# A change to a kernel

A Trainium2 kernel in raw Bass. Each change is traced through the code before it is run; then its result is given, and at the end why.

## The inputs

From the reference program:

~~~python
kernel_name = 'mk_sandwich_d1_jaxref_r8_3c449b'
_drawn_inputs = setup_inputs
def setup_inputs(seed: int=0):
    np.random.seed(seed)
    _w = jnp.asarray
    def _L0_attn_setup():
        import jax, jax.numpy as jnp
        import numpy as np
        DIM = 128
        N_HEADS = 16
        N_KV = 4
        HEAD_DIM = DIM // N_HEADS
        GROUP = N_HEADS // N_KV
        KV_DIM = N_KV * HEAD_DIM
        B, S = (2, 256)
        key = jax.random.key(seed)
        ks = jax.random.split(key, 5)
        scale = 1.0 / np.sqrt(DIM)
        return {'x': jax.random.normal(ks[0], (B, S, DIM), dtype=jnp.float32), 'W_qkv': jax.random.normal(ks[1], (DIM, DIM + 2 * KV_DIM), dtype=jnp.float32) * scale, 'b_qkv': jnp.zeros((DIM + 2 * KV_DIM,), dtype=jnp.float32), 'W_out': jax.random.normal(ks[2], (DIM, DIM), dtype=jnp.float32) * scale, 'b_out': jnp.zeros((DIM,), dtype=jnp.float32)}
    _L0_attn_in = _L0_attn_setup()
    def _L0_ffn_setup():
        import jax, jax.numpy as jnp
        import numpy as np
        THRESH_FACTOR = 0.7
        def ternary_quantize(w):
            delta = THRESH_FACTOR * jnp.mean(jnp.abs(w))
            return jnp.where(w > delta, 1.0, jnp.where(w < -delta, -1.0, 0.0)).astype(w.dtype)
        key = jax.random.key(seed)
        k1, k2, k3 = jax.random.split(key, 3)
        B, S, D_IN, D_OUT = (8, 512, 128, 128)
        inp = {'input': jax.random.normal(k1, (B, S, D_IN), dtype=jnp.float32), 'weight': jax.random.normal(k2, (D_OUT, D_IN), dtype=jnp.float32) * (1.0 / np.sqrt(D_IN)), 'alpha': jnp.ones((1,), dtype=jnp.float32), 'bias': jax.random.normal(k3, (D_OUT,), dtype=jnp.float32) * (1.0 / np.sqrt(D_IN))}
        return inp
    _L0_ffn_in = _L0_ffn_setup()
    _d = {'L0_attn_x': _L0_attn_in['x'], 'L0_attn_W_qkv': _L0_attn_in['W_qkv'], 'L0_attn_b_qkv': _L0_attn_in['b_qkv'], 'L0_attn_W_out': _L0_attn_in['W_out'], 'L0_attn_b_out': _L0_attn_in['b_out'], 'L0_ffn_weight': _L0_ffn_in['weight'], 'L0_ffn_alpha': _L0_ffn_in['alpha'], 'L0_ffn_bias': _L0_ffn_in['bias']}
    _x0 = _d['L0_attn_x']
    _d['L0_attn_x'] = jax.random.normal(jax.random.fold_in(jax.random.key(seed), 1), (32, 256, 128), dtype=_x0.dtype)
    del _x0
    return _d
def setup_inputs(seed=0):
    import zlib
    import numpy as np
    out = dict(_drawn_inputs(seed))
    spreads = {'L0_attn_b_qkv': (0.0, 0.1), 'L0_attn_b_out': (0.0, 0.1)}
    factors = {'L0_ffn_bias': 8.0}
    for name, (base, spread) in spreads.items():
        noise = np.random.default_rng([zlib.crc32(name.encode()), seed]).standard_normal(out[name].shape)
        drawn = base * np.exp(spread * noise) if base else spread * noise
        out[name] = jnp.asarray(drawn.astype(out[name].dtype))
    for name, factor in factors.items():
        out[name] = (out[name] * factor).astype(out[name].dtype)
    return out
~~~

## The kernel

This version passes the check below. Parts that the changes do not touch are left out, as marked.

~~~python
from contextlib import ExitStack
import concourse.bass as bass
from concourse import mybir
F32 = mybir.dt.float32
BF16 = mybir.dt.bfloat16
ALU = mybir.AluOpType
ACT = mybir.ActivationFunctionType
AX_X = mybir.AxisListType.X
B, S, D = 32, 256, 128
NH, NKV, HD = 16, 4, 8
G = NH // NKV
NLO = 2
BL = 64
NB = S // BL
TT = S // 128
# ... lines 16 to 29 stand in the diff
    def on(self, lag):
        return 0 <= self.t0 - lag < B
    def b(self, lag):
        return self.t0 - lag
    def n(self, lag, per, more=0):
        v = per * (self.t0 - lag) + more
        return v if self.it is None else self.it * (RING * per) + v
    def group(self, first):
        v = (self.t0 - first) // GRP
        return v if self.it is None else self.it + v
def run_steps(eng, step):
    for t in range(FIRST):
        step(Step(t))
    with eng.Fori(0, LOOPS) as it:
        for j in range(RING):
# ... lines 45 to 54 stand in the diff
        def psum(name, shape):
            return ctx.enter_context(nc.psum_tensor(name, shape, F32))
        def sem(name):
            return ctx.enter_context(nc.semaphore(name))
        wq_sb = sb("wq_sb", [D, 128], F32)
        wk_sb = sb("wk_sb", [D, 128], F32)
        wv_sb = sb("wv_sb", [D, 32], F32)
# ... lines 62 to 79 stand in the diff
        wneg = sb("wneg", [D, D], F32)
        wsum = sb("wsum", [D, 1], F32)
        delta = sb("delta", [D, 2], F32)
        weff = sb("weff", [D, D], F32)
        X = sb("X", [128, B * TT, D], F32)
        xn1 = sb("xn1", [128, TT, D], F32)
        xn1T = sb("xn1T", [128, S], F32)
        QK = sb("QK", [128, 2, S], F32)
# ... lines 88 to 104 stand in the diff
        A2 = sb("A2", [128, TT, D], F32)
        xn3 = sb("xn3", [128, TT, D], F32)
        xn3T = sb("xn3T", [128, S], F32)
        F1 = sb("F1", [128, TT, D], F32)
        F2 = sb("F2", [128, TT, D], F32)
        stats = [sb(f"stats{i}", [128, TT, 6], F32) for i in range(4)]
        mv = [sb(f"mv{i}", [128, TT, 2], F32) for i in range(4)]
        vareps = [sb(f"vareps{i}", [128, TT], F32) for i in range(4)]
        mhalf = sb("mhalf", [128, TT], F32)
        rstd = [sb(f"rstd{i}", [128, TT], F32) for i in range(4)]
        ps_st = [psum(f"ps_st{i}", [128, 2, 512]) for i in range(2)]
        ps_mx = [psum(f"ps_mx{i}", [128, 512]) for i in range(2)]
        ps_y = psum("ps_y", [128, NLO, S])
        ps_w = psum("ps_w", [128, 512])
        s_const = sem("s_const")
        s_passed = sem("s_passed")
        s_x = sem("s_x")
# ... lines 122 to 127 stand in the diff
        s_ln = [sem(f"s_ln{i}") for i in range(4)]
        s_rstd = [sem(f"s_rstd{i}") for i in range(4)]
        s_xn1 = sem("s_xn1")
        s_xt_ps = sem("s_xt_ps")
        s_xt = sem("s_xt")
# ... lines 133 to 139 stand in the diff
        s_p2 = sem("s_p2")
        s_p3 = sem("s_p3")
        s_kp = sem("s_kp")
        s_stack = [sem(f"s_stack{i}") for i in range(2)]
        s_mx_ps = sem("s_mx_ps")
        s_mx = sem("s_mx")
        s_mp = sem("s_mp")
        s_mt_ps = sem("s_mt_ps")
        s_mt = sem("s_mt")
        s_mrow = sem("s_mrow")
        s_st_ps = sem("s_st_ps")
        s_exp = sem("s_exp")
        s_pv = sem("s_pv")
# ... lines 153 to 158 stand in the diff
        s_a1 = sem("s_a1")
        s_a2 = sem("s_a2")
        s_x1 = sem("s_x1")
        s_xn3 = sem("s_xn3")
        s_x3_ps = sem("s_x3_ps")
        s_x3 = sem("s_x3")
        s_ff_ps = sem("s_ff_ps")
# ... lines 166 to 179 stand in the diff
            for back in range(1, (FFN + 1) * len(ORDER)):
                ago, k = -((at - back) // len(ORDER)), (at - back) % len(ORDER)
                lag, freed = WORK[ORDER[k]]
                if 0 <= s.t0 - ago - lag < B:
                    per = 2 if freed is s_qk else 1
                    return freed, s.n(lag, per, per * (1 - ago))
            return None, 0
        def settle(eng):
            eng.sem_inc(s_passed, 1)
        block = ctx.enter_context(nc.Block())
        @block.sync
        def _(sp):
            xv = x.rearrange("(n b) (j p) d -> n p (b j) d", b=GRP, p=128)
            ov = out.rearrange("(n b) (j p) d -> n p (b j) d", b=GRP, p=128)
            def rows(g):
                return X[:, bass.ds(g * (GRP * TT), GRP * TT), :]
            def load(g):
                sp.dma_start(rows(g), xv[bass.ds(g, 1)].rearrange("n p r d -> (n p) r d")).then_inc(s_x, 16)
# ... lines 198 to 224 stand in the diff
                    if b >= RING:
                        sp.wait_ge(s_st_ps, s.n(PROJ, CHUNKS, CHUNKS * (1 - RING)))
                    sp.dma_start(q[MAXROW:MAXROW + 2, :, :], zrow[:, :]).then_inc(s_stack[i], 16)
                    sp.wait_ge(s_p1, s.n(PROJ, 1, 1))
                    for c in (0, 1, 2):
                        sp.dma_start(q[8 * c:8 * c + 8, :, :], part1[i][:, 0, :]).then_inc(s_stack[i], 16)
                    sp.wait_ge(s_p2, s.n(PROJ, 1, 1))
                    for c in (3, 4):
# ... lines 233 to 243 stand in the diff
                    sp.dma_start(ov[bass.ds(g, 1)].rearrange("n p r d -> (n p) r d"), rows(g)).then_inc(s_store, 16)
            run_steps(sp, step)
# ... lines 246 to 256 stand in the diff
                gp.wait_ge(s_ln[k], s.n(lag, 3, 3))
                if s.b(lag) >= 1:
                    gp.wait_ge((s_xn1, s_a2, s_xn3, s_f2)[k], s.n(lag, 1))
# ... lines 260 to 281 stand in the diff
                                     ALU.subtract).then_inc(s_p3, 1)
                inverse(s, OUT, 1)
                if s.on(OUT):
                    xs = X[:, bass.ds(s.n(OUT, TT), TT), :]
                    gp.wait_ge(s_a2, s.n(OUT, 1, 1))
                    settle(gp)
# ... lines 288 to 293 stand in the diff
                    settle(gp)
                    gp.tensor_tensor(xs, xs, F2[:], ALU.add).then_inc(s_fin, 1)
            run_steps(gp, step)
        @block.scalar
        def _(act):
            def exp(s, n):
                if not s.on(ATT):
                    return
                banks = ST_CHUNKS[n][2]
                act.wait_ge(s_st_ps, s.n(ATT, CHUNKS, n + 1))
                if s.b(ATT) * CHUNKS + n >= 2:
                    act.wait_ge(s_pv, s.n(ATT, CHUNKS, n - 1))
                nc.scalar.activation(PT[n % 2][:, 0:512 * banks],
                                     ps_st[n % 2][:, 0:banks, :].rearrange("p a c -> p (a c)"),
                                     ACT.Exp, scale=SCALE).then_inc(s_exp, 1)
            def step(s):
# ... lines 310 to 328 stand in the diff
                        act.wait_ge(s_ff_ps, s.n(FFN, 1))
                    nc.scalar.copy(xn3T[:], ps_w[:, 0:S]).then_inc(s_x3, 1)
                exp(s, 1)
                if s.on(PROJ):
                    act.wait_ge(s_qk_ps, s.n(PROJ, 1, 1))
                    if s.b(PROJ) >= 1:
                        act.wait_ge(s_r1, s.n(PROJ, 1))
                    nc.scalar.activation(QK[:, 0, :], ps_w[:, 0:S], ACT.Identity, bias=bq_sb[:, 0:1]).then_inc(s_qk, 1)
                    nc.scalar.activation(QK[:, 1, :], ps_w[:, S:2 * S], ACT.Identity,
                                         bias=bk_sb[:, 0:1]).then_inc(s_qk, 1)
                for n in range(2, CHUNKS):
                    exp(s, n)
            act.wait_ge(s_const, CONST)
            run_steps(act, step)
        @block.vector
# ... lines 344 to 382 stand in the diff
            dve.wait_ge(s_wchain, 4)
            nc.vector.tensor_scalar(delta[:, 1:2], delta[:, 0:1], -1.0, None, ALU.mult).then_inc(s_wchain, 1)
            dve.wait_ge(s_wchain, 5)
            nc.vector.tensor_scalar(wabs[:], wf_sb[:], delta[:, 0:1], None, ALU.is_gt).then_inc(s_wchain, 1)
            nc.vector.tensor_scalar(wneg[:], wf_sb[:], delta[:, 1:2], None, ALU.is_lt).then_inc(s_wchain, 1)
            dve.wait_ge(s_wchain, 7)
# ... lines 389 to 394 stand in the diff
                last.then_inc(s_ln[k], 1)
                dve.wait_ge(s_ln[k], s.n(lag, 3, 1))
                if s.b(lag) >= 1:
                    dve.wait_ge((s_xn1, s_a2, s_xn3, s_f2)[k], s.n(lag, 1))
                settle(dve)
                for j in range(TT):
                    last = nc.vector.bn_aggr(mv[k][:, j, :], stats[k][:, j, :])
                last.then_inc(s_ln[k], 1)
                dve.wait_ge(s_ln[k], s.n(lag, 3, 2))
                nc.vector.tensor_scalar(vareps[k][:], mv[k][:, :, 1], EPS, None, ALU.add).then_inc(s_ln[k], 1)
            def norm(s, lag, k, src, dst, done):
                dve.wait_ge(s_rstd[k], s.n(lag, 1, 1))
                for j in range(TT):
                    last = nc.vector.tensor_scalar(dst[:, j, :], src(j), mv[k][:, j, 0:1], rstd[k][:, j:j + 1],
                                                   ALU.subtract, ALU.mult)
                last.then_inc(done, 1)
            def x_tile(s, lag):
                return lambda j: X[:, bass.ds(s.n(lag, TT, j), 1), :].rearrange("p a d -> p (a d)")
# ... lines 413 to 429 stand in the diff
                if s.on(TURN):
# ... lines 431 to 437 stand in the diff
                if s.on(PROJ):
                    if s.t0 % GRP == 0:
                        dve.wait_ge(s_x, (s.group(0) + 1) * 16)
                    spread(s, PROJ, 0, x_tile(s, PROJ))
                maxima(s, 0)
                if s.on(PROJ):
# ... lines 444 to 454 stand in the diff
                        b2 = s.b(PROJ) // 2
                        dve.wait_ge(s_stack[i], b2 * STACK if s.it is None else s.it * (2 * STACK) + b2 * STACK)
                    nc.vector.tensor_copy(part1[i][:], QK[:]).then_inc(s_p1, 1)
                maxima(s, 3)
# ... lines 459 to 472 stand in the diff
                maxima(s, 5)
                maxima(s, 6)
                if s.on(OUT):
                    dve.wait_ge(s_op_ps, s.n(OUT, 1, 1))
                    if s.b(OUT) >= 1:
                        dve.wait_ge(s_a2, s.n(OUT, 1))
                    nc.vector.tensor_tensor(A1[:], ps_w[:, 0:S].rearrange("p (j d) -> p j d", j=TT), bo_sb[:],
                                            ALU.add).then_inc(s_a1, 1)
                    dve.wait_ge(s_a1, s.n(OUT, 1, 1))
                    spread(s, OUT, 1, lambda j: A1[:, j, :])
                maxima(s, 7)
                if s.on(OUT):
                    if s.b(OUT) >= 1:
                        dve.wait_ge(s_x1, s.n(OUT, 1))
                    norm(s, OUT, 1, lambda j: A1[:, j, :], A2, s_a2)
                if s.on(PROJ):
# ... lines 489 to 497 stand in the diff
                    dve.wait_ge(s_x1, s.n(OUT, 1, 1))
                    spread(s, OUT, 2, x_tile(s, OUT))
                if s.on(FFN):
                    dve.wait_ge(s_ff_ps, s.n(FFN, 1, 1))
                    if s.b(FFN) >= 1:
                        dve.wait_ge(s_f2, s.n(FFN, 1))
                    nc.vector.tensor_tensor(F1[:], ps_w[:, 0:S].rearrange("p (j d) -> p j d", j=TT), bf_sb[:],
                                            ALU.add).then_inc(s_f1, 1)
                    dve.wait_ge(s_f1, s.n(FFN, 1, 1))
                    spread(s, FFN, 3, lambda j: F1[:, j, :])
# ... lines 508 to 512 left out
                if s.on(FFN):
                    if s.b(FFN) >= 1:
                        dve.wait_ge(s_fin, s.n(FFN, 1))
                    norm(s, FFN, 3, lambda j: F1[:, j, :], F2, s_f2)
            run_steps(dve, step)
# ... lines 518 to 527 stand in the diff
                    pe.wait_ge(sm, v)
            def st(s, n):
# ... lines 530 to 611 stand in the diff
                pv(s, 0)
                if s.on(PROJ):
                    pe.wait_ge(s_xn1, s.n(PROJ, 1, 1))
                    take(s, "x1")
                    for j in range(TT):
                        last = pe.transpose(ps_w[:, 128 * j:128 * j + 128], xn1[:, j, :], id_sb[:])
                    last.then_inc(s_xt_ps, 1)
                mx(s, 2)
                if s.on(FFN):
                    pe.wait_ge(s_xn3, s.n(FFN, 1, 1))
                    take(s, "x3")
                    for j in range(TT):
                        last = pe.transpose(ps_w[:, 128 * j:128 * j + 128], xn3[:, j, :], id_sb[:])
                    last.then_inc(s_x3_ps, 1)
                st(s, 2)
                pv(s, 1)
                if s.on(PROJ):
                    pe.wait_ge(s_xt, s.n(PROJ, 1, 1))
                    take(s, "qk")
                    pe.matmul(ps_w[:, 0:S], wq_sb[:], xn1T[:], start=True, stop=True)
                    pe.matmul(ps_w[:, S:2 * S], wk_sb[:], xn1T[:], start=True, stop=True).then_inc(s_qk_ps, 1)
                mx(s, 3)
                mx(s, 4)
                st(s, 3)
                pv(s, 2)
                if s.on(PROJ):
                    take(s, "v")
# ... lines 639 to 645 stand in the diff
                mx(s, 6)
                st(s, 4)
                pv(s, 3)
                if s.on(OUT):
                    pe.wait_ge(s_yn, s.n(OUT, 1, 1))
                    take(s, "op")
                    for j in range(TT):
                        for lo in range(NLO):
                            last = pe.matmul(ps_w[:, D * j:D * j + D], yn[:, lo, 128 * j:128 * j + 128],
                                             wo_sb[:, lo, :], start=(lo == 0), stop=(lo == NLO - 1))
                    last.then_inc(s_op_ps, 1)
# ... lines 657 to 659 left out
                if s.on(FFN):
                    pe.wait_ge(s_x3, s.n(FFN, 1, 1))
                    take(s, "ff")
                    for j in range(TT):
                        last = pe.matmul(ps_w[:, D * j:D * j + D], xn3T[:, 128 * j:128 * j + 128], weff[:],
                                         start=True, stop=True)
                    last.then_inc(s_ff_ps, 1)
# ... lines 667 to 670 left out
def kernel(**inputs):
    import numpy as np
    import concourse.bacc as bacc
    from concourse.bass_utils import run_bass_kernel_spmd
    f = np.float32
    w_qkv = np.ascontiguousarray(inputs["L0_attn_W_qkv"])
    b_qkv = np.ascontiguousarray(inputs["L0_attn_b_qkv"])
    wq = w_qkv[:, :128].reshape(D, NH, HD).transpose(0, 2, 1).reshape(D, 128)
    bq = b_qkv[:128].reshape(NH, HD).T.reshape(128, 1)
# ... lines 680 to 713 stand in the diff
    got = run_bass_kernel_spmd(nc, [arrays], core_ids=[0])
    return got.results[0]["out"]
~~~

## The check

Each version is built for the chip and then run in the instruction-level simulator with its race detector on. The run must end, and the outputs must be finite and agree with the reference within bounds. A version can fail by a data race, a semaphore race, a deadlock, NaN or inf, wrong values, a read of memory that it has not written, or a refusal by the build. The simulator fills memory that was never written with NaN and refuses most reads of bytes that still belong to an earlier tile. The race detector takes semaphore waits and drains, with what follows from them, as order. Queue order serves between TensorE's matmuls and transposes, except in the row-tile case below; on another engine it does not order a compute instruction's write after an earlier compute instruction's read, whatever the distance. It also counts as data races, when nothing orders them, two engines on one PSUM bank and 32-partition quadrant, reads included; two matmuls from different row tiles of one tiling mode into one bank and quadrant; and two Pool instructions in which different Q7 cores both read or both write the same 16 partitions, the cores being counted from each operand's start partition. A wait on an engine's compute instruction covers its earlier compute instructions. Most reads of SBUF or PSUM bytes last written under another tensor's name are refused, padding included.

## Change 1, to the kernel above

~~~diff
--- before.py
+++ after.py
@@ -16,14 +16,15 @@
 EPS = 1e-5
 SCALE = HD ** -0.5
 BIG = 1.0e30
+SLOT = G * BL
 MAXROW = 6 * HD
 RING = 4
 GRP = 4
 CHUNKS = 6
 BANKS = 10
-PROJ, MAX, TURN, ATT, OUT, FFN = range(6)
+PROJ, MAX, TURN, ATT, DIV, OUT, FFN = range(7)
 STEPS = B + FFN
-FIRST, LOOPS = 6, 6
+FIRST, LOOPS = 7, 6
 class Step:
     def __init__(self, t0, it=None):
         self.t0, self.it = t0, it
@@ -45,10 +46,14 @@
             step(Step(FIRST + j, it))
     for t in range(FIRST + RING * LOOPS, STEPS):
         step(Step(t))
-ST_CHUNKS = [(lo, blocks, banks) for lo in range(NLO) for blocks, banks in (((0,), 2), ((1, 3), 2), ((2,), 1))]
-MX_BANKS = [(lo, g, n, blocks) for lo in range(NLO)
-            for g, n, blocks in ((0, 2, (3,)), (2, 2, (3,)), (0, 2, (2, 0)), (2, 2, (2, 0)), (0, 4, (1,)))]
-def build(nc, x, wq, wk, wv, wo, bq, bk, bv, bo, wf, alpha, bf, ident, qmask, kmask, vmask, densel, out):
+ST_CHUNKS = [(lo, mats, banks) for lo in range(NLO) for mats, banks in (
+    ([(0, True, 0, 1, 0), (0, False, 1, 1, 1), (0, False, 2, 2, 2)], 2),
+    ([(3, True, 3, 1, 0), (1, True, 1, 1, 1), (1, False, 2, 2, 2)], 2),
+    ([(2, True, 2, 1, 0), (2, False, 3, 1, 1)], 1))]
+PV_CHUNKS = [[(0, 0)], [(3, 0), (1, 1)], [(2, 0)]] * NLO
+MX_BANKS = [bank for kv in range(0, NKV, 2) for bank in (
+    [(kv, 3)], [(kv + 1, 3)], [(kv, 2), (kv, 0)], [(kv + 1, 2), (kv + 1, 0)], [(kv, 1), (kv + 1, 1)])]
+def build(nc, x, wq, wk, wv, wo, bq, bk, bo, wf, alpha, bf, ident, qfix, kfix, vmask, bvw, out):
     with ExitStack() as ctx:
         def sb(name, shape, dt):
             return ctx.enter_context(nc.sbuf_tensor(name, shape, dt))
@@ -62,18 +67,18 @@
         wo_sb = sb("wo_sb", [128, NLO, D], F32)
         bq_sb = sb("bq_sb", [128, 1], F32)
         bk_sb = sb("bk_sb", [128, 1], F32)
-        bv_sb = sb("bv_sb", [128, NB * NLO, 16], F32)
-        vbias = sb("vbias", [128, NB * NLO, 16], F32)
+        bv_sb = sb("bv_sb", [128, NLO, 128], F32)
         bo_sb = sb("bo_sb", [128, TT, D], F32)
         wf_sb = sb("wf_sb", [D, D], F32)
         al_sb = sb("al_sb", [128, 1], F32)
         bf_sb = sb("bf_sb", [128, TT, D], F32)
         id_sb = sb("id_sb", [128, 128], F32)
         idb = sb("idb", [128, 128], BF16)
-        qm_sb = sb("qm_sb", [128, BL], F32)
-        km_sb = sb("km_sb", [128, 2, BL], F32)
-        vm_sb = sb("vm_sb", [128, NLO * NB, 16], F32)
-        ds_sb = sb("ds_sb", [128, 2], F32)
+        qf_sb = sb("qf_sb", [128, S], F32)
+        kf_sb = sb("kf_sb", [128, 2, S], F32)
+        qfb = sb("qfb", [128, S], BF16)
+        kfb = sb("kfb", [128, 2 * S], BF16)
+        vm_sb = sb("vm_sb", [128, 2 * NLO * NB, HD], F32)
         ones = sb("ones", [128, 128], F32)
         zrow = sb("zrow", [2, NH * S], BF16)
         wabs = sb("wabs", [D, D], F32)
@@ -88,17 +93,19 @@
         part1 = [sb(f"part1_{i}", [128, 2, S], BF16) for i in range(2)]
         part2 = [sb(f"part2_{i}", [128, 2, S], BF16) for i in range(2)]
         part3 = [sb(f"part3_{i}", [128, 2, S], BF16) for i in range(2)]
-        kparts = [sb(f"kparts_{i}", [96, 2, S], BF16) for i in range(2)]
+        kparts = [sb(f"kparts_{i}", [96, S], BF16) for i in range(2)]
         rest = sb("rest", [128, 2, S], F32)
         QS = [sb(f"QS{i}", [128, NH, S], BF16) for i in range(RING)]
         KS = [sb(f"KS{i}", [128, NKV, 2, S], BF16) for i in range(RING)]
-        VB = [sb(f"VB{i}", [128, NB * NLO, 32], F32) for i in range(RING)]
-        M = [sb(f"M{i}", [128, NLO, G, NB], F32) for i in range(2)]
-        Mp = sb("Mp", [128, 2, NLO * G * NB], BF16)
-        MpT = sb("MpT", [2 * NLO * G * NB, 128], BF16)
+        VB = [sb(f"VB{i}", [128, NB * NLO * 2, 2 * HD], F32) for i in range(RING)]
+        M = [sb(f"M{i}", [128, NKV, 2, NB], F32) for i in range(2)]
+        Mp = sb("Mp", [128, 2, NKV * 2 * NB], BF16)
+        MpT = sb("MpT", [4 * NKV, 2 * S], BF16)
         PT = [sb(f"PT{i}", [128, 1024], F32) for i in range(2)]
         Y = sb("Y", [128, NLO, S], F32)
-        den = sb("den", [128, NLO, S], F32)
+        den = sb("den", [128, NLO * S // 16], F32)
+        rec = sb("rec", [128, NLO * S // 16], F32)
+        rec_dram = nc.dram_tensor("rec_dram", [8, NLO * S], F32).ap()
         rden = sb("rden", [128, NLO, S], F32)
         yn = sb("yn", [128, NLO, S], F32)
         A1 = sb("A1", [128, TT, D], F32)
@@ -122,6 +129,9 @@
         s_store = sem("s_store")
         s_setup = sem("s_setup")
         s_setg = sem("s_setg")
+        s_fix = sem("s_fix")
+        s_fixed = sem("s_fixed")
+        s_bo = sem("s_bo")
         s_wps = sem("s_wps")
         s_wchain = sem("s_wchain")
         s_weff = sem("s_weff")
@@ -133,7 +143,6 @@
         s_qk_ps = sem("s_qk_ps")
         s_qk = sem("s_qk")
         s_v_ps = sem("s_v_ps")
-        s_v = sem("s_v")
         s_vb = sem("s_vb")
         s_p1 = sem("s_p1")
         s_r1 = sem("s_r1")
@@ -153,6 +162,7 @@
         s_y = sem("s_y")
         s_den = sem("s_den")
         s_rec = sem("s_rec")
+        s_recd = sem("s_recd")
         s_shift = sem("s_shift")
         s_yn = sem("s_yn")
         s_op_ps = sem("s_op_ps")
@@ -166,14 +176,14 @@
         s_f1 = sem("s_f1")
         s_f2 = sem("s_f2")
         s_fin = sem("s_fin")
-        consts = [(wq_sb, wq), (wk_sb, wk), (wv_sb, wv), (wo_sb, wo), (bq_sb, bq), (bk_sb, bk), (bv_sb, bv),
-                  (bo_sb, bo), (wf_sb, wf), (al_sb, alpha), (bf_sb, bf), (id_sb, ident), (km_sb, kmask),
-                  (vm_sb, vmask), (ds_sb, densel), (qm_sb, qmask)]
+        consts = [(wq_sb, wq), (wk_sb, wk), (wv_sb, wv), (wo_sb, wo), (bq_sb, bq), (bk_sb, bk), (bv_sb, bvw),
+                  (bo_sb, bo), (wf_sb, wf), (al_sb, alpha), (bf_sb, bf), (id_sb, ident), (kf_sb, kfix),
+                  (vm_sb, vmask), (qf_sb, qfix)]
         CONST = 16 * len(consts)
         STACK = 16 * 10
-        SETUP = 7
+        FIXED = 16 * 2 * RING
         WORK = {"turn": (TURN, s_mt), "x1": (PROJ, s_xt), "x3": (FFN, s_x3), "qk": (PROJ, s_qk),
-                "v": (PROJ, s_v), "op": (OUT, s_a1), "ff": (FFN, s_f1)}
+                "v": (PROJ, s_vb), "op": (OUT, s_a1), "ff": (FFN, s_f1)}
         ORDER = list(WORK)
         def last_work(s, user):
             at = ORDER.index(user)
@@ -198,27 +208,29 @@
             load(0)
             for dst, src in consts:
                 sp.dma_start(dst[:], src).then_inc(s_const, 16)
-            sp.wait_ge(s_setup, SETUP)
+            sp.wait_ge(s_fix, 2)
+            for i in range(RING):
+                sp.dma_start(QS[i][MAXROW:128], qfb[MAXROW:128, :].unsqueeze(1)
+                             .broadcast_to([128 - MAXROW, NH, S])).then_inc(s_fixed, 16)
+                sp.dma_start(KS[i][MAXROW:128].rearrange("r h v s -> r h (v s)"), kfb[MAXROW:128, :].unsqueeze(1)
+                             .broadcast_to([128 - MAXROW, NKV, 2 * S])).then_inc(s_fixed, 16)
             sp.wait_ge(s_setg, 1)
-            sp.wait_ge(s_const, CONST)
+            sp.wait_ge(s_fixed, FIXED)
             def step(s):
                 if s.on(TURN):
                     sp.wait_ge(s_mt, s.n(TURN, 1, 1))
-                    q = QS[s.b(TURN) % RING]
-                    for hi in range(2):
-                        sp.dma_start(q[MAXROW:MAXROW + 2, 8 * hi:8 * hi + 8, :],
-                                     MpT[:, 64 * hi:64 * hi + 64]).then_inc(s_mrow, 16)
+                    sp.dma_start(QS[s.b(TURN) % RING][MAXROW:MAXROW + 2, :, :], MpT[:]).then_inc(s_mrow, 16)
                 if s.t0 % GRP == 3 and s.t0 < B - 1:
                     g = s.group(3 - GRP)
                     sp.wait_ge(s_x, g * 16)
                     settle(sp)
                     load(g)
-                if s.on(OUT):
-                    sp.wait_ge(s_rec, s.n(OUT, 1, 1))
-                    settle(sp)
-                    if s.b(OUT) >= 1:
-                        sp.wait_ge(s_yn, s.n(OUT, 1))
-                    sp.dma_start(rden[0:112], den[16:128]).then_inc(s_shift, 16)
+                if s.on(DIV):
+                    sp.wait_ge(s_y, s.n(DIV, 1, 1))
+                    if s.b(DIV) >= 1:
+                        settle(sp)
+                        sp.wait_ge(s_rec, s.n(DIV, 1))
+                    sp.dma_start(den[:], Y[HD:128:2 * HD].rearrange("r a s -> r (a s)")).then_inc(s_den, 16)
                 if s.on(PROJ):
                     b = s.b(PROJ)
                     q, k, i = QS[b % RING], KS[b % RING], b % 2
@@ -233,11 +245,22 @@
                         sp.dma_start(q[8 * c:8 * c + 8, :, :], part2[i][:, 0, :]).then_inc(s_stack[i], 16)
                     sp.wait_ge(s_p3, s.n(PROJ, 1, 1))
                     sp.dma_start(q[40:48, :, :], part3[i][:, 0, :]).then_inc(s_stack[i], 16)
+                if s.on(DIV):
+                    sp.wait_ge(s_rec, s.n(DIV, 1, 1))
+                    if s.b(DIV) >= 1:
+                        settle(sp)
+                        sp.wait_ge(s_yn, s.n(DIV, 1))
+                    sp.dma_start(rec_dram.rearrange("k (c n) -> (k c) n", c=16), rec[:]).then_inc(s_recd, 16)
+                    sp.wait_ge(s_recd, s.n(DIV, 16, 16))
+                    sp.dma_start(rden[:].rearrange("r a s -> r (a s)"),
+                                 rec_dram.unsqueeze(1).broadcast_to([8, 16, NLO * S])).then_inc(s_shift, 16)
+                if s.on(PROJ):
                     sp.wait_ge(s_kp, s.n(PROJ, 1, 1))
                     for r, n in ((0, 3), (24, 2), (40, 1)):
                         sp.dma_start(k[r:r + 8 * n].rearrange("r h v s -> r (h v s)"),
-                                     kparts[i][0:32 * n]).then_inc(s_stack[i], 16)
-                if s.on(FFN) and s.t0 % GRP == 0:
+                                     kparts[i][0:32 * n].unsqueeze(1).broadcast_to([32 * n, 2, S]))\
+                          .then_inc(s_stack[i], 16)
+                if s.on(FFN) and s.b(FFN) % GRP == GRP - 1:
                     g = s.group(FFN + GRP - 1)
                     sp.wait_ge(s_fin, s.n(FFN, 1, 1))
                     settle(sp)
@@ -246,11 +269,9 @@
             sp.wait_ge(s_store, 16 * (B // GRP))
         @block.gpsimd
         def _(gp):
-            gp.memset(zrow[:], 0.0)
             gp.memset(mhalf[:], -0.5)
-            for i in range(RING):
-                last = gp.memset(KS[i][0:64], 0.0)
-            gp.memset(rden[:], 1.0).then_inc(s_setg, 1)
+            gp.memset(zrow[:], 0.0).then_inc(s_setg, 1)
+            gp.wait_ge(s_setg, 1)
             def inverse(s, lag, k):
                 if not s.on(lag):
                     return
@@ -260,22 +281,11 @@
                 gp.tensor_tensor(rstd[k][:], vareps[k][:], mhalf[:], ALU.pow).then_inc(s_rstd[k], 1)
             def step(s):
                 inverse(s, PROJ, 0)
-                if s.on(OUT):
-                    gp.wait_ge(s_y, s.n(OUT, 1, 1))
-                    if s.b(OUT) >= 1:
-                        gp.wait_ge(s_shift, s.n(OUT, 16))
-                    settle(gp)
-                    gp.tensor_scalar(den[:], Y[:], ds_sb[:, 0:1], ds_sb[:, 1:2], ALU.mult, ALU.add).then_inc(s_den, 1)
                 if s.on(PROJ):
                     gp.wait_ge(s_p1, s.n(PROJ, 1, 1))
                     if s.b(PROJ) >= 1:
                         gp.wait_ge(s_p3, s.n(PROJ, 1))
                     gp.tensor_tensor(rest[:], QK[:], part1[s.b(PROJ) % 2][:], ALU.subtract).then_inc(s_r1, 1)
-                if s.on(OUT):
-                    gp.wait_ge(s_shift, s.n(OUT, 16, 16))
-                    if s.b(OUT) >= 1:
-                        gp.wait_ge(s_op_ps, s.n(OUT, 1))
-                    gp.tensor_tensor(yn[:], Y[:], rden[:], ALU.mult).then_inc(s_yn, 1)
                 if s.on(PROJ):
                     gp.wait_ge(s_p2, s.n(PROJ, 1, 1))
                     gp.tensor_tensor(part3[s.b(PROJ) % 2][:], rest[:], part2[s.b(PROJ) % 2][:],
@@ -288,6 +298,11 @@
                     gp.tensor_tensor(xs, xs, A2[:], ALU.add).then_inc(s_x1, 1)
                 inverse(s, OUT, 2)
                 inverse(s, FFN, 3)
+                if s.on(DIV):
+                    gp.wait_ge(s_shift, s.n(DIV, 16, 16))
+                    if s.b(DIV) >= 1:
+                        gp.wait_ge(s_op_ps, s.n(DIV, 1))
+                    gp.tensor_tensor(yn[:], Y[:], rden[:], ALU.mult).then_inc(s_yn, 1)
                 if s.on(FFN):
                     xs = X[:, bass.ds(s.n(FFN, TT), TT), :]
                     gp.wait_ge(s_f2, s.n(FFN, 1, 1))
@@ -310,19 +325,21 @@
                 if s.on(TURN):
                     act.wait_ge(s_mt_ps, s.n(TURN, 1, 1))
                     if s.b(TURN) >= 1:
-                        act.wait_ge(s_mrow, s.n(TURN, 32))
-                    nc.scalar.copy(MpT[:], ps_w[0:64, 0:128]).then_inc(s_mt, 1)
-                if s.on(OUT):
-                    act.wait_ge(s_pv, s.n(OUT, CHUNKS, CHUNKS))
-                    if s.b(OUT) >= 1:
-                        act.wait_ge(s_yn, s.n(OUT, 1))
+                        act.wait_ge(s_mrow, s.n(TURN, 16))
+                    nc.scalar.copy(MpT[:].rearrange("r (n i) -> r i n", i=NB),
+                                   ps_w[0:16, :].rearrange("r (i n) -> r i n", i=NB)).then_inc(s_mt, 1)
+                if s.on(DIV):
+                    act.wait_ge(s_pv, s.n(DIV, CHUNKS, CHUNKS))
+                    if s.b(DIV) >= 1:
+                        act.wait_ge(s_yn, s.n(DIV, 1))
                     nc.scalar.copy(Y[:], ps_y[:]).then_inc(s_y, 1)
                 exp(s, 0)
                 if s.on(PROJ):
                     act.wait_ge(s_xt_ps, s.n(PROJ, 1, 1))
                     if s.b(PROJ) >= 1:
                         act.wait_ge(s_v_ps, s.n(PROJ, 1))
-                    nc.scalar.copy(xn1T[:], ps_w[:, 0:S]).then_inc(s_xt, 1)
+                    nc.scalar.copy(xn1T[:].rearrange("p (n i) -> p i n", i=NB),
+                                   ps_w[:, 0:S].rearrange("p (i n) -> p i n", i=NB)).then_inc(s_xt, 1)
                 if s.on(FFN):
                     act.wait_ge(s_x3_ps, s.n(FFN, 1, 1))
                     if s.b(FFN) >= 1:
@@ -344,39 +361,21 @@
         def _(dve):
             dve.memset(ones[:], 1.0).then_inc(s_wchain, 1)
             dve.wait_ge(s_const, CONST)
+            nc.vector.tensor_copy(qfb[:], qf_sb[:]).then_inc(s_fix, 1)
+            nc.vector.tensor_copy(kfb[:], kf_sb[:].rearrange("p v s -> p (v s)")).then_inc(s_fix, 1)
             nc.vector.tensor_copy(idb[:], id_sb[:]).then_inc(s_setup, 1)
             for i in range(RING):
-                last = nc.vector.memset(QS[i][0:64], 0.0)
-            last.then_inc(s_setup, 1)
-            for i in range(RING):
-                for h in range(NH):
-                    last = nc.vector.tensor_copy(QS[i][64:128, h, :].rearrange("p (n c) -> p n c", n=NB),
-                                                 qm_sb[64:128, :].unsqueeze(1).broadcast_to([64, NB, BL]))
-            last.then_inc(s_setup, 1)
-            dve.wait_ge(s_setg, 1)
-            for i in range(RING):
-                for h in range(NKV):
-                    for v in range(2):
-                        last = nc.vector.tensor_copy(
-                            KS[i][32:128, h, v, :].rearrange("p (n c) -> p n c", n=NB)
-                            if False else KS[i][64:128, h, v, :].rearrange("p (n c) -> p n c", n=NB),
-                            km_sb[64:128, v, :].unsqueeze(1).broadcast_to([64, NB, BL]))
-            last.then_inc(s_setup, 1)
-            for i in range(RING):
-                for h in range(NKV):
-                    for v in range(2):
-                        last = nc.vector.tensor_copy(
-                            KS[i][32:64, h, v, :].rearrange("p (n c) -> p n c", n=NB),
-                            km_sb[32:64, v, :].unsqueeze(1).broadcast_to([32, NB, BL]))
-            last.then_inc(s_setup, 1)
-            for i in range(RING):
-                last = nc.vector.tensor_copy(VB[i][:, :, 16:32], vm_sb[:])
+                last = nc.vector.tensor_copy(VB[i][:, :, HD:2 * HD], vm_sb[:])
             last.then_inc(s_setup, 1)
             nc.vector.tensor_scalar(wneg[:], wf_sb[:], -1.0, None, ALU.mult).then_inc(s_wchain, 1)
             dve.wait_ge(s_wchain, 2)
             nc.vector.tensor_tensor(wabs[:], wf_sb[:], wneg[:], ALU.max).then_inc(s_wchain, 1)
             dve.wait_ge(s_wchain, 3)
             nc.vector.reduce_sum(wsum[:], wabs[:], AX_X).then_inc(s_setup, 1)
+            dve.wait_ge(s_wps, 1)
+            for j in range(TT):
+                last = nc.vector.tensor_tensor(bo_sb[:, j, :], ps_w[:, 128:256], bo_sb[:, j, :], ALU.add)
+            last.then_inc(s_bo, 1)
             dve.wait_ge(s_wps, 1)
             nc.vector.tensor_scalar(delta[:, 0:1], ps_w[:, 0:1], 1.0 / (D * D), 0.7, ALU.mult,
                                     ALU.mult).then_inc(s_wchain, 1)
@@ -389,6 +388,7 @@
             nc.vector.tensor_tensor(wneg[:], wabs[:], wneg[:], ALU.subtract).then_inc(s_wchain, 1)
             dve.wait_ge(s_wchain, 8)
             nc.vector.tensor_scalar(weff[:], wneg[:], al_sb[:, 0:1], None, ALU.mult).then_inc(s_weff, 1)
+            dve.wait_ge(s_bo, 1)
             def spread(s, lag, k, src):
                 for j in range(TT):
                     last = nc.vector.bn_stats(stats[k][:, j, :], src(j))
@@ -413,17 +413,21 @@
             def maxima(s, n):
                 if not s.on(MAX):
                     return
-                lo, g, heads, blocks = MX_BANKS[n]
                 if n == 0 and s.b(MAX) >= 2:
                     dve.wait_ge(s_mp, s.n(MAX, 2, -2))
                 dve.wait_ge(s_mx_ps, s.n(MAX, BANKS, n + 1))
+                m = M[s.b(MAX) % 2][:].rearrange("p k g i -> p (k g) i")
+                if MX_BANKS[n][0][1] == 1:
+                    parts = [(2 * MX_BANKS[n][0][0], 4, 1)]
+                else:
+                    parts = [(2 * kv, 2, i) for kv, i in MX_BANKS[n]]
                 at = 0
-                for i in blocks:
-                    w = BL * (i + 1)
+                for pair, pairs, i in parts:
+                    w = pairs * BL * (i + 1)
                     last = nc.vector.tensor_reduce(
-                        M[s.b(MAX) % 2][:, lo, g:g + heads, i],
-                        ps_mx[n % 2][:, at:at + heads * w].rearrange("p (h t) -> p h t", h=heads), AX_X, ALU.max)
-                    at += heads * w
+                        m[:, pair:pair + pairs, i],
+                        ps_mx[n % 2][:, at:at + w].rearrange("p (h t) -> p h t", h=pairs), AX_X, ALU.max)
+                    at += w
                 last.then_inc(s_mx, 1)
             def step(s):
                 i = s.b(PROJ) % 2
@@ -431,7 +435,7 @@
                     dve.wait_ge(s_mx, s.n(TURN, BANKS, BANKS))
                     if s.b(TURN) >= 1:
                         dve.wait_ge(s_mt_ps, s.n(TURN, 1))
-                    m = M[s.b(TURN) % 2][:].rearrange("p a g i -> p (a g i)")
+                    m = M[s.b(TURN) % 2][:].rearrange("p k g i -> p (k g i)")
                     nc.vector.tensor_copy(Mp[:, 0, :], m).then_inc(s_mp, 1)
                     dve.wait_ge(s_mp, s.n(TURN, 2, 1))
                     nc.vector.tensor_tensor(Mp[:, 1, :], m, Mp[:, 0, :], ALU.subtract).then_inc(s_mp, 1)
@@ -444,11 +448,13 @@
                     if s.b(PROJ) >= 1:
                         dve.wait_ge(s_xt_ps, s.n(PROJ, 1))
                     norm(s, PROJ, 0, x_tile(s, PROJ), xn1, s_xn1)
-                if s.on(OUT):
-                    dve.wait_ge(s_den, s.n(OUT, 1, 1))
-                    nc.vector.reciprocal(den[:], den[:]).then_inc(s_rec, 1)
                 maxima(s, 1)
                 maxima(s, 2)
+                if s.on(DIV):
+                    dve.wait_ge(s_den, s.n(DIV, 16, 16))
+                    if s.b(DIV) >= 1:
+                        dve.wait_ge(s_recd, s.n(DIV, 16))
+                    nc.vector.reciprocal(rec[:], den[:]).then_inc(s_rec, 1)
                 if s.on(PROJ):
                     dve.wait_ge(s_qk, s.n(PROJ, 2, 2))
                     if s.b(PROJ) >= 2:
@@ -459,14 +465,10 @@
                 maxima(s, 4)
                 if s.on(PROJ):
                     dve.wait_ge(s_v_ps, s.n(PROJ, 1, 1))
-                    if s.b(PROJ) >= 1:
-                        dve.wait_ge(s_vb, s.n(PROJ, 1))
-                    nc.vector.tensor_tensor(vbias[:], ps_w[:, 0:128].rearrange("p (n c) -> p n c", c=16), bv_sb[:],
-                                            ALU.add).then_inc(s_v, 1)
-                    dve.wait_ge(s_v, s.n(PROJ, 1, 1))
                     if s.b(PROJ) >= RING:
                         dve.wait_ge(s_pv, s.n(PROJ, CHUNKS, CHUNKS * (1 - RING)))
-                    nc.vector.tensor_tensor(VB[s.b(PROJ) % RING][:, :, 0:16], vbias[:], vm_sb[:],
+                    nc.vector.tensor_tensor(VB[s.b(PROJ) % RING][:, :, 0:HD],
+                                            ps_w[:, 0:128].rearrange("p (n c) -> p n c", c=HD), vm_sb[:],
                                             ALU.mult).then_inc(s_vb, 1)
                     dve.wait_ge(s_r1, s.n(PROJ, 1, 1))
                     nc.vector.tensor_copy(part2[i][:], rest[:]).then_inc(s_p2, 1)
@@ -489,9 +491,7 @@
                     dve.wait_ge(s_p2, s.n(PROJ, 1, 1))
                     dve.wait_ge(s_p3, s.n(PROJ, 1, 1))
                     for p, part in enumerate((part1[i], part2[i], part3[i])):
-                        for v in range(2):
-                            last = nc.vector.tensor_copy(kparts[i][32 * p:32 * p + 32, v, :],
-                                                         part[32 * p:32 * p + 32, 1, :])
+                        last = nc.vector.tensor_copy(kparts[i][32 * p:32 * p + 32, :], part[32 * p:32 * p + 32, 1, :])
                     last.then_inc(s_kp, 1)
                 maxima(s, 8)
                 if s.on(OUT):
@@ -518,10 +518,13 @@
         @block.tensor
         def _(pe):
             pe.wait_ge(s_const, CONST)
-            pe.wait_ge(s_setup, SETUP)
+            for lo in range(NLO):
+                pe.matmul(ps_w[:, 128:256], bv_sb[:, lo, :], wo_sb[:, lo, :], start=(lo == 0), stop=(lo == NLO - 1))
+            pe.wait_ge(s_setup, 3)
             pe.wait_ge(s_wchain, 1)
             pe.matmul(ps_w[:, 0:1], ones[:], wsum[:], start=True, stop=True).then_inc(s_wps, 1)
             pe.wait_ge(s_weff, 1)
+            pe.wait_ge(s_bo, 1)
             def take(s, user):
                 sm, v = last_work(s, user)
                 if sm is not None:
@@ -530,82 +533,72 @@
                 if not s.on(ATT):
                     return
                 if n == 0:
-                    pe.wait_ge(s_mrow, s.n(ATT, 32, 32))
+                    pe.wait_ge(s_mrow, s.n(ATT, 16, 16))
                 if s.b(ATT) * CHUNKS + n >= 2:
                     pe.wait_ge(s_exp, s.n(ATT, CHUNKS, n - 1))
-                lo, blocks, banks = ST_CHUNKS[n]
-                q, k = QS[s.b(ATT) % RING], KS[s.b(ATT) % RING]
-                heads = G // banks
-                for bank in range(banks):
-                    at = 0
-                    for i in blocks:
-                        w = S - BL * i
-                        dst = ps_st[n % 2][:, bank, at:at + heads * w].rearrange("p (h s) -> p h s", h=heads)
-                        for diag in (True, False):
-                            cut = slice(0, BL) if diag else slice(BL, w)
-                            if cut.start >= w:
-                                continue
-                            for hi in range(2):
-                                h = hi * 8 + lo * G + bank * heads
-                                last = pe.matmul(dst[64 * hi:64 * hi + 64, :, cut],
-                                                 k[:, 2 * hi + lo, 0 if diag else 1, BL * i:BL * i + BL],
-                                                 q[:, h:h + heads, BL * i + cut.start:BL * i + cut.stop],
-                                                 start=True, stop=True, skip_group_check=True)
-                        at += heads * w
+                lo, mats, _ = ST_CHUNKS[n]
+                q = QS[s.b(ATT) % RING][:].rearrange("p h (s j) -> p j h s", j=NB)
+                k = KS[s.b(ATT) % RING][:].rearrange("p k v (s i) -> p k v i s", i=NB)
+                dst = ps_st[n % 2][:].rearrange("p a c -> p (a c)")
+                for i, diag, j, nj, slot in mats:
+                    for hi in range(2):
+                        h = hi * 8 + lo * G
+                        last = pe.matmul(dst[64 * hi:64 * hi + 64, SLOT * slot:SLOT * (slot + nj)],
+                                         k[:, 2 * hi + lo, 0 if diag else 1, i, :], q[:, j:j + nj, h:h + G, :],
+                                         start=True, stop=True, skip_group_check=True)
                 last.then_inc(s_st_ps, 1)
             def pv(s, n):
                 if not s.on(ATT):
                     return
-                lo, blocks, banks = ST_CHUNKS[n]
-                heads = G // banks
+                lo = ST_CHUNKS[n][0]
                 pe.wait_ge(s_exp, s.n(ATT, CHUNKS, n + 1))
                 if n == 0:
                     pe.wait_ge(s_vb, s.n(ATT, 1, 1))
                     if s.b(ATT) >= 1:
                         pe.wait_ge(s_y, s.n(ATT, 1))
                 v = VB[s.b(ATT) % RING]
-                at = 0
-                for i in blocks:
-                    w = S - BL * i
+                p = PT[n % 2][:].rearrange("p (j g s) -> p g j s", g=G, s=BL)
+                for i, slot in PV_CHUNKS[n]:
+                    at = 2 * (NLO * i + lo)
                     for g in range(G):
-                        c = 512 * (g // heads) + at + (g % heads) * w
-                        last = pe.matmul(ps_y[32 * g:32 * g + 32, lo, BL * i:S], v[:, NLO * i + lo, :],
-                                         PT[n % 2][:, c:c + w], start=(i == 0), stop=(i == 2))
-                    at += heads * w
+                        last = pe.matmul(ps_y[32 * g:32 * g + 32, lo, BL * i:S],
+                                         v[:, at:at + 2, :].rearrange("p a c -> p (a c)"),
+                                         p[:, g, slot:slot + NB - i, :], start=(i == 0), stop=(i == 2))
                 last.then_inc(s_pv, 1)
             def mx(s, n):
                 if not s.on(MAX):
                     return
-                lo, g0, heads, blocks = MX_BANKS[n]
                 b = s.b(MAX)
                 if n == 0:
                     v = (b // 2 + 1) * STACK
                     pe.wait_ge(s_stack[b % 2], v if s.it is None else s.it * (2 * STACK) + v)
                 if b * BANKS + n >= 2:
                     pe.wait_ge(s_mx, s.n(MAX, BANKS, n - 1))
-                q, k = QS[b % RING], KS[b % RING]
+                q = QS[b % RING][:].rearrange("p h s -> p (h s)")
+                k = KS[b % RING][:].rearrange("p k v (s i) -> p k v s i", i=NB)
                 at = 0
-                for i in blocks:
-                    w = BL * (i + 1)
-                    for g in range(heads):
-                        for diag in (True, False):
-                            cut = slice(BL * i, w) if diag else slice(0, BL * i)
-                            if cut.stop <= cut.start:
-                                continue
-                            for hi in range(2):
-                                last = pe.matmul(ps_mx[n % 2][64 * hi:64 * hi + 64, at + cut.start:at + cut.stop],
-                                                 q[:, hi * 8 + lo * G + g0 + g, BL * i:BL * i + BL],
-                                                 k[:, 2 * hi + lo, 0 if diag else 1, cut],
-                                                 start=True, stop=True, skip_group_check=True)
-                        at += w
+                for kv, i in MX_BANKS[n]:
+                    for pair in range(2):
+                        h = kv * G + 2 * pair
+                        queries = q[:, h * S + i:(h + 2) * S:NB]
+                        last = pe.matmul(ps_mx[n % 2][:, at:at + BL], queries, k[:, kv, 0, :, i],
+                                         start=True, stop=True, skip_group_check=True)
+                        at += BL
+                        if i:
+                            last = pe.matmul(ps_mx[n % 2][:, at:at + BL * i], queries, k[:, kv, 1, :, 0:i],
+                                             start=True, stop=True, skip_group_check=True)
+                            at += BL * i
                 last.then_inc(s_mx_ps, 1)
             def step(s):
                 st(s, 0)
                 if s.on(TURN):
                     pe.wait_ge(s_mp, s.n(TURN, 2, 2))
                     take(s, "turn")
-                    pe.matmul(ps_w[0:64, 0:128], Mp[:].rearrange("p a c -> p (a c)"), idb[:], start=True,
-                              stop=True).then_inc(s_mt_ps, 1)
+                    parts = Mp[:].rearrange("p a (c i) -> p i (a c)", i=NB)
+                    for i in range(NB):
+                        last = pe.matmul(ps_w[0:16, 128 * i:128 * i + 128], parts[:, i, :], idb[:], start=True,
+                                         stop=True, skip_group_check=True)
+                    last.then_inc(s_mt_ps, 1)
                 mx(s, 0)
                 mx(s, 1)
                 st(s, 1)
@@ -639,7 +632,7 @@
                     for i in range(NB):
                         for hi in range(2):
                             last = pe.matmul(ps_w[64 * hi:64 * hi + 64, 32 * i:32 * i + 32],
-                                             xn1T[:, BL * i:BL * i + BL], wv_sb[:], start=True,
+                                             xn1T[:, i:S:NB], wv_sb[:], start=True,
                                              stop=True, skip_group_check=True)
                     last.then_inc(s_v_ps, 1)
                 mx(s, 5)
@@ -680,34 +673,34 @@
     wk = w_qkv[:, 128:160].reshape(D, NKV, HD).transpose(0, 2, 1).reshape(D, 32)
     bk = b_qkv[128:160].reshape(NKV, HD).T.reshape(32, 1)
     wv = w_qkv[:, 160:].reshape(D, 2, NLO, HD).transpose(0, 2, 1, 3).reshape(D, 32)
-    bv = b_qkv[160:].reshape(2, NLO, HD).transpose(1, 0, 2).reshape(1, 1, 32)
     wo = np.zeros((G, 2, 2, HD, NLO, D), f)
-    wo[:, 0] = np.asarray(inputs["L0_attn_W_out"]).reshape(2, NLO, G, HD, D).transpose(2, 0, 3, 1, 4)
-    r = np.arange(128)
-    qmask = np.zeros((128, BL), f)
-    qmask[64:] = np.arange(BL)[None, :] < np.arange(BL)[:, None]
-    kmask = np.zeros((128, 2, BL), f)
-    kmask[64:, 0] = -BIG * np.eye(BL, dtype=f)
-    kmask[MAXROW:MAXROW + 2] = -1.0
-    vmask = (r[:, None] // 64 == np.arange(16)[None, :] // HD).astype(f)
-    densel = np.stack([(r // 16) % 2, 1 - (r // 16) % 2], 1).astype(f)
+    wo[:, :, 0] = np.asarray(inputs["L0_attn_W_out"]).reshape(2, NLO, G, HD, D).transpose(2, 0, 3, 1, 4)
+    bvw = np.zeros((G, 2, 2, HD, NLO, 128), f)
+    bvw[:, :, 0] = b_qkv[160:].reshape(2, NLO, HD).transpose(0, 2, 1)[None, :, :, :, None]
+    qfix = np.zeros((128, BL), f)
+    qfix[64:] = np.arange(BL)[None, :] < np.arange(BL)[:, None]
+    kfix = np.zeros((128, 2, BL), f)
+    kfix[64:, 0] = -BIG * np.eye(BL, dtype=f)
+    kfix[MAXROW:MAXROW + 2] = -1.0
+    half = (np.arange(128)[:, None] // 64 == np.arange(2)[None, :]).astype(f)
     arrays = {
         "x": inputs["L0_attn_x"],
         "wq": wq, "wk": np.tile(wk, (1, 4)), "wv": wv, "wo": wo.reshape(128, NLO, D),
-        "bq": bq, "bk": np.tile(bk, (4, 1)), "bv": np.tile(bv.reshape(1, NLO, 16), (128, NB, 1)),
+        "bq": bq, "bk": np.tile(bk, (4, 1)),
         "bo": np.broadcast_to(np.asarray(inputs["L0_attn_b_out"]), (128, TT, D)),
         "wf": np.asarray(inputs["L0_ffn_weight"]).T,
         "alpha": np.broadcast_to(np.asarray(inputs["L0_ffn_alpha"]), (128, 1)),
         "bf": np.broadcast_to(np.asarray(inputs["L0_ffn_bias"]), (128, TT, D)),
-        "ident": np.eye(128, dtype=f), "qmask": qmask, "kmask": kmask,
-        "vmask": np.broadcast_to(vmask[:, None, :], (128, NB * NLO, 16)), "densel": densel,
+        "ident": np.eye(128, dtype=f), "qfix": np.repeat(qfix, NB, 1), "kfix": np.repeat(kfix, NB, 2),
+        "vmask": np.broadcast_to(half[:, None, :, None], (128, NB * NLO, 2, HD)).reshape(128, -1, HD),
+        "bvw": bvw.reshape(128, NLO, 128),
     }
     arrays = {f"in_{k}": np.ascontiguousarray(v) for k, v in arrays.items()}
     nc = bacc.Bacc("TRN2", target_bir_lowering=False, num_devices=1)
     args = [nc.dram_tensor(k, v.shape, mybir.dt.from_np(v.dtype), kind="ExternalInput").ap()
             for k, v in arrays.items()]
-    names = ["x", "wq", "wk", "wv", "wo", "bq", "bk", "bv", "bo", "wf", "alpha", "bf", "ident", "qmask", "kmask",
-             "vmask", "densel"]
+    names = ["x", "wq", "wk", "wv", "wo", "bq", "bk", "bo", "wf", "alpha", "bf", "ident", "qfix", "kfix", "vmask",
+             "bvw"]
     args = dict(zip(arrays, args))
     o = nc.dram_tensor("out", (B, S, D), F32, kind="ExternalOutput").ap()
     build(nc, *[args[f"in_{k}"] for k in names], o)
~~~

### Trace

1. Inventory, in diff order.
- Constants: `SLOT`=256, lag `DIV`=4 inserted, OUT=5, FFN=6, `FIRST`=7, STEPS=38.
- Tables `ST_CHUNKS`, `MX_BANKS` are rebuilt, `PV_CHUNKS` is added.
- Buffers: `bv_sb`, `qf_sb`, `kf_sb`, `qfb`, `kfb`, `vm_sb`, `kparts`, `VB`, `M`, `Mp`, `MpT`, `den`, `rec`, DRAM `rec_dram`.
- Semaphores: `s_fix`, `s_fixed`, `s_bo`, `s_recd` added; `s_v` removed; `WORK["v"]` frees on `s_vb`.
- SP: fixed rows by DMA, one `s_mrow` DMA, den/rec/rden DMAs, new store condition.
- Pool: memsets and den arithmetic removed, `yn` moved to DIV.
- ACT: permuting copies into `MpT` and `xn1T`; Y at DIV.
- DVE: setup, `bo_sb` update, maxima, reciprocal, V mask, `kparts`.
- PE: bias matmul, `st`, `pv`, `mx`, turn, v.
- Host: wo, bvw, qfix, kfix, vmask.

2. Loop bounds. The loop covers t=7..30, with 31..37 unrolled. At t=7 the lags give b=7,6,5,4,3,2,1, so every `b >= 1` test is true; at t=30 PROJ is 30 and FFN is 24. `b >= RING` and `b >= 2` hold too. Loads: t=3 gives g=1; t=7+4it gives 2+it up to 7; t=31 is excluded. That is eight with `load(0)`. Stores: b(FFN)%4==3 first at t=9, `group(9)`=0+it, then t=33 gives 6 and t=37 gives 7. Eight stores match the final wait.

3. Setup. `s_setup` receives idb, VB and wsum: 3, equal to `pe.wait_ge(s_setup, 3)`. `s_wchain` still counts ones 1, wneg 2, wabs 3, delta 4 and 5, pair 7, 8. `s_fix` is 2. `s_fixed` gets 8 DMAs x 16 = 128 = `FIXED`, and SP waits for all of it before any zrow DMA. SP lost its `s_const` wait, but `s_fix` comes from DVE after its own `CONST` wait.

4. Does `pe.matmul(ps_w[:, 0:1], ... start=True)` destroy the bias product in columns 128:256? The Trainium skill's PSUM page says start clears written bits, not data, and the product is already complete. DVE reads after `s_wps`, PE reuses `ps_w` only after `s_bo` and `s_weff`. DVE itself waits `s_bo` before A1 reads `bo_sb`. No overlap remains.

5. Removed memsets: are all 128 rows of QS and KS written? Fixed DMAs fill 48..127. q rows 8c for c=0..5 fill 0..47; k rows 0..23, 24..39, 40..47. All written, and `s_stack` still counts 1+3+2+1+3=10 DMAs, 160. Rows 48,49 of q are zeroed by zrow each batch. The zrow DMA waits for `s_st_ps` of batch b-4 through `CHUNKS * (1 - RING)`. `kparts` to KS: the source row is hd*4+kv, repeated twice for v, and the destination is r,(h v s): 32n*512 = 8n*2048.

6. Token order. `xn1T` column 4n+i holds token 64i+n. `st` reads q as "(s j) -> j h s" and k as "(s i) -> i s", consistent. `np.repeat(qfix, NB, 1)` puts mask s at columns 4s..4s+3, as needed. V reads `xn1T[:, i:S:NB]`, block i. PV writes `BL*i:S` in natural order, so Y and the output projection are natural.

7. `st` slots. Chunk 0: slots 0, 1, then 2..3 with 512 columns, exactly bank 1. Chunk 1: block 3 at slot 0, block 1 at slots 1..3. Chunk 2: slots 0,1, one bank. No matmul crosses a bank. PT order is (j g s), which `p` undoes; `(1,1)` takes slots 1:4 for queries 1..3 and `(3,0)` takes slot 0:1. ps_y start occurs at i=0 covering 0:S; lo=1's start clears bits of lo=0 only after all of lo=0's i=2. The partial sums are therefore safe.

8. Maxima. Bank widths: 2x256=512; 2x192+2x64=512; 4x128=512. `queries` has stop (h+2)*S and step 4, 128 entries for i=0..3, last h=14 ending at 4096. DVE's offsets advance by w as PE's advance, and the pair index 2kv+pair is head/2. Ten banks match `BANKS`.

9. Turn. `parts[:, i, :]` merges a stride 32 and c stride 4 with 8 c values, giving 16 columns. Result row a*8+c, column 128i+n with n=64*(head in pair)+s. `MpT` column 4n+i = 256*(head)+4s+i, the QS column. 16x512 = 2x16x256. Four writes fill exactly one bank; ACT reads after `s_mt_ps`, and `take` uses `s_mt`. MpT reuse waits `s_mrow` at 16b; ATT waits 16(b+1). One increment of 16 per batch fits both.

10. V layout. The ps_w column is 32i+16lo+8hi+hd, so 8-wide group 4i+2lo+hi = at+hi. vmask selects partition half hi; VB columns HD.. hold the mask from setup. Output rows are 32g+16hi+{0..7 values, 8..15 sums}. wo[:, :, 0] and bvw[:, :, 0] match that. Since normalized weights sum to one, bv@wo folded into bo is exact up to rounding. With v's reader now `s_vb`, `take("op")` is still ordered after the DVE read.

11. DIV buffers. SP waits `s_y`, reads rows 8,24,..,120 of Y: 8x512=128x32. den reuse waits `s_rec` at b; rec reuse waits `s_recd` at 16b; rec_dram and rden reuse wait `s_yn` at b, which follows `s_shift` of the previous batch. Does the DRAM readback race? The DMA page says same-queue DMAs are not ordered and only the completion semaphore is; `sp.wait_ge(s_recd, s.n(DIV, 16, 16))` stands between them. rden partition 16k+c gets row k, the denominator of rows 16k..16k+15. Y overwrite waits `s_yn`, which implies den's DMA and Pool's read ended.

12. yn lost its `s_y` wait on Pool; `s_shift` follows `s_recd`, `s_rec`, `s_den`, `s_y` in turn. Overwrite of yn waits `s_op_ps` at b. Each of these DMA semaphores has one DMA in flight at a time.

13. Is there a cycle? Step t: ACT copies Y after `s_yn` from step t-1; PE `pv(0)` waits that copy, and it precedes `exp(0)` on ACT. SP issues den before waiting `s_p1`; DVE waits `s_den` just before part1. SP needs p3 before the rec DMA; p3 needs PE v, which needs only exp and `s_y`. Pool's yn(t) waits PE op(t), which uses yn(t-1). Pool serves inverse OUT and FFN before yn, so DVE and PE are not held. The store waits `s_fin` after yn's `s_shift` DMA was issued. The chain always moves forward.

14. Space: growth is about 2 KiB against large freed slack; PSUM remains 4+2+1+1=8 banks. GpSimd touches no PSUM. Matmul operands differ in rank but match in element counts (512 against 2x4x64); the Trainium skill does not say how the builder treats that, and encoding up to three free dims fits.

15. Weighing. No fault is found. The riskiest new access is the rec_dram round trip, closed by the `s_recd` wait and the `s_yn` reuse wait; next is the permuted MpT layout, closed by the index match in step 9. The forecast is a pass, the residual doubt being builder shape rules for the new access patterns.

Verdict before the run: it passes the check (chance of passing: 84 in 100).

### Result

The version passed the check.

## Why change 1 passed

A near version failed with a data race:

~~~text
RaceCondition: Single-core race (core 0)
READ(mhalf) without proper synchronization with prior op WRITE(mhalf) which is Pool instruction #5, but this READ is only synchronized with Pool instructions through #4.
Prior Instruction I-488 :  PL Memset out=[dt.float32@mhalf_set:[[2, 128], [1, 2]]] mode=Const constant=3204448256 
Current Instruction I-491 :  PL TensorTensor wait:S[s_ln0]>=3 out=[dt.float32@rstd0_set:[[2, 128], [1, 2]]] in=[dt.float32@vareps0_set:[[2, 128], [1, 2]], dt.float32@mhalf_set:[[2, 128], [1, 2]]] op=AluOpType.pow  update:S[s_rstd0]++1
~~~

From that version to this one:

~~~diff
--- before.py
+++ after.py
@@ -272,4 +272,5 @@
             gp.memset(mhalf[:], -0.5)
             gp.memset(zrow[:], 0.0).then_inc(s_setg, 1)
+            gp.wait_ge(s_setg, 1)
             def inverse(s, lag, k):
                 if not s.on(lag):
~~~

The place where the near version broke was Pool's setup. Before the change, `gp.memset(mhalf[:], -0.5)` also had no wait of its own. `inverse` was safe because DVE ran `dve.wait_ge(s_setg, 1)` before anything that raises `s_ln[0]`, so the pow's wait on `s_ln[k]` carried Pool's memsets with it. The change deletes that DVE wait along with the mask copies.

The added `gp.wait_ge(s_setg, 1)` replaces it. `s_setg` now rises on the `zrow` memset, issued after the `mhalf` memset, and the stated check says that a wait on an engine's compute instruction covers its earlier compute instructions.

The near version differs only by lacking this line. Its message names the pair: Memset I-488 writes `mhalf`, Pool instruction #5, and TensorTensor I-491 reads it while waiting only for `S[s_ln0]>=3`, synchronized through #4. The deciding rule comes from the check's text and this message: Pool's issue order does not order the read after the write.

Chip behaviour was not run. The GPSIMD page's warning concerns a different core's partitions; both operands here span 128 partitions, likely with matching cores.

The trace in hindsight. The forecast was right, but no step reached this place. Step 1 lists the memsets as removed and misses both the added `gp.wait_ge(s_setg, 1)` and the deleted DVE wait; step 3 counts setup semaphores without testing `mhalf`.

Step 13 is false in "needs only exp and `s_y`": before v, PE also waits on others, among them `s_mx`, `s_mp`, `s_xn1`, `s_xn3` and `s_xt`.

Step 14 is false in "large freed slack": the listed buffers grow by a net 1784 bytes per partition, so nothing is freed on balance.

Step 11 did the real work on the DRAM round trip, closed by `s_recd`. The pass settles step 14's doubt about operand ranks for the builder and simulator.

To carry over. When a setup hunk deletes another engine's wait on a Pool semaphore, check each Pool read of a Pool-written constant: that wait may have been its only ordering, passed on through the other engine's increments.
